# A change to a kernel

A Trainium2 kernel in raw Bass. Each change is traced through the code before it is run; then its result is given, and at the end why.

## The inputs

From the reference program:

~~~python
kernel_name = 'mk_seq_postln_d1_jaxref_r8_6c5482'
~~~

The reference program's inputs, by name, type and shape:

~~~text
L0_attn_x: float32 [32, 256, 128]
L0_attn_W_attn: float32 [384, 128]
L0_attn_W_proj: float32 [128, 128]
L0_attn_lora_attn_A: float32 [128, 64]
L0_attn_lora_attn_B: float32 [64, 384]
L0_attn_lora_proj_A: float32 [128, 64]
L0_attn_lora_proj_B: float32 [64, 128]
L0_attn_bn_gamma: float32 [384]
L0_attn_bn_beta: float32 [384]
L0_ffn_router_ln_scale: float32 [128]
L0_ffn_router_ln_bias: float32 [128]
L0_ffn_router_w: float32 [8, 128]
L0_ffn_router_b: float32 [8]
L0_ffn_expert_ln_scale: float32 [8, 128]
L0_ffn_expert_ln_bias: float32 [8, 128]
L0_ffn_w1: float32 [8, 512, 128]
L0_ffn_b1: float32 [8, 512]
L0_ffn_w2: float32 [8, 128, 512]
L0_ffn_b2: float32 [8, 128]
~~~

## The kernel

This version passes the check below. Parts that the changes do not touch are left out, as marked.

~~~python
from contextlib import ExitStack
import concourse.bass as bass
# ... lines 3 to 8 stand in the diff
ACT = mybir.ActivationFunctionType
AXX = mybir.AxisListType.X
P = 128
MASKED = -1e30
EPS_BN = 1e-5
EPS_POST = 1e-5
EPS_FFN = 1e-6
RSQRT_GUESS = float(0x5F3759DF)
RSQRT_OPS = 14
class Progress:
    def __init__(self, eng, sem):
        self.eng, self.sem, self.base, self.n = eng, sem, 0, 0
    def did(self, ins):
        ins.then_inc(self.sem, 1)
        self.n += 1
    def settle(self):
        self.eng.wait_ge(self.sem, self.base + self.n)
def wait(eng, sem, value):
    if isinstance(value, int) and value <= 0:
        return
    eng.wait_ge(sem, value)
def run_steps(eng, step, total, unroll, front, back, progress=None, per_step=0):
    loops = (total - front - back) // unroll
    for k in range(front):
        step(k, k % unroll, k // unroll, k)
    if loops:
        start = progress.n if progress else 0
        with eng.Fori(0, loops) as i:
            if progress:
                progress.base = eng.snap(i * (unroll * per_step))
            for j in range(front, front + unroll):
                step(eng.snap(i * unroll + j), j % unroll, eng.snap(i + j // unroll), None)
            if progress:
                assert progress.n - start == unroll * per_step, (progress.n - start, unroll * per_step)
        if progress:
            progress.base, progress.n = 0, start + loops * unroll * per_step
    for k in range(front + loops * unroll, total):
        step(k, k % unroll, k // unroll, k)
def build(nc, x, w_attn, w_proj, la_a, la_b, lp_a, lp_b, gamma, beta, r_ls, r_lb, r_w, r_b,
          e_ls, e_lb, w1, b1, w2, b2, out):
    NB, T, C = x.shape
    E, H, _ = w1.shape
    R = la_a.shape[1]
    HC = H // P
    NTOK = NB * T
    NT = NTOK // P
    TPB = T // P
    CAP = NTOK + P
    DUMMY = E * CAP
    NTILE = 2 * NT + E - 1 + 1
    NTILE += NTILE % 2
    assert C == P and TPB == 2
    queue = nc.dram_tensor("queue", [DUMMY + E * P, P], F32, kind="Internal").ap()
    yrows = nc.dram_tensor("yrows", [NTILE * P, P], F32, kind="Internal").ap()
    with ExitStack() as ctx:
        def sb(name, shape, dt=F32):
            return ctx.enter_context(nc.sbuf_tensor(name, shape, dt))
        def sem(name):
            return ctx.enter_context(nc.semaphore(name))
        bank = [ctx.enter_context(nc.psum_tensor(f"bank{i}", [P, 512], F32)) for i in range(8)]
        xT = sb("xT", [P, NTOK])
        x_all = sb("x_all", [P, NT, P])
        w1T = sb("w1T", [P, E, H])
# ... lines 72 to 78 stand in the diff
        late_used = [0]
        def late(shape):
            n, at = 1, late_used[0]
            for d in shape[1:]:
                n *= d
            late_used[0] += n
            assert late_used[0] <= NTOK
            names = "abcd"[:len(shape) - 1]
            return xT[:, at:at + n].rearrange(f"p ({' '.join(names)}) -> p {' '.join(names)}",
                                              **dict(zip(names, shape[1:])))
# ... lines 89 to 95 stand in the diff
        inv_c = sb("inv_c", [1, P])
        iota_e = sb("iota_e", [P, E])
        part = sb("part", [P, 1])
        one_col = sb("one_col", [P, 1])
        s_const, s_par, s_go = sem("s_const"), sem("s_par"), sem("s_go")
        s_pe, s_dve, s_act, s_pool = sem("s_pe"), sem("s_dve"), sem("s_act"), sem("s_pool")
        CH, RING = 4, 4
        NCH = NT // CH
        xin = sb("xin", [P, RING, CH, 132])
        s_xin = [sem(f"s_xin{i}") for i in range(RING)]
        s_t1, s_cp1 = sem("s_t1"), sem("s_cp1")
        s_ev = [sem("s_ev_act"), sem("s_ev_dve")]
# ... lines 108 to 125 left out
        bn_i = sb("bn_i", [P, 3], I32)
        wpmT = sb("wpmT", [P, P])
        wp2T = sb("wp2T", [P, P])
        tv_bc = sb("tv_bc", [P, P])
        MT = sb("MT", [P, P])
# ... lines 131 to 136 stand in the diff
        w1n = sb("w1n", [P, 2, HC, P])
        w2n = sb("w2n", [P, 2, H])
        b1r = sb("b1r", [1, 2, H])
        w1raw = sb("w1raw", [P, 2, H])
        l_bc = sb("l_bc", [P, 2, P])
        el_d = sb("el_d", [P, E])
        s_w = [sem("s_w0"), sem("s_w1")]
        s_w1t, s_w2t, s_w1c, s_w2c, s_lbc, s_w1f, s_w1o = [sem(n) for n in (
            "s_w1t", "s_w2t", "s_w1c", "s_w2c", "s_lbc", "s_w1f", "s_w1o")]
# ... lines 146 to 169 stand in the diff
            "s_xts", "s_z", "s_v", "s_zs", "s_vs", "s_sc", "s_mx", "s_p", "s_pt", "s_pts", "s_y", "s_xh",
            "s_xht", "s_xhts", "s_lg", "s_oh", "s_rk", "s_pos", "s_vv", "s_ln", "s_rr")]
        s_scat = [sem(f"s_scat{i}") for i in range(U)]
        cnt = sb("cnt", [P, E])
        tiles, incl, tb0 = sb("tiles", [P, E]), sb("incl", [P, E]), sb("tb0", [P, E])
        ebase = sb("ebase", [P, E])
# ... lines 176 to 179 left out
        kP_iota = sb("kP_iota", [P, NT])
        full = sb("full", [P, E, NT])
# ... lines 182 to 184 left out
        tab_row, tab_e = sb("tab_row", [1, NTILE], I32), sb("tab_e", [1, NTILE], I32)
        padp = sb("padp", [P, E], I32)
        padf = sb("padf", [P, E])
        ohs = late([P, NT * 2, E])
        yf = sb("yf", [P, NT * 2])
        gd = sb("gd", [P, NT])
        s_tot, s_tab, s_pad, s_padd, s_zero, s_gd, s_ge, s_gates = [sem(n) for n in (
            "s_tot", "s_tab", "s_pad", "s_padd", "s_zero", "s_gd", "s_ge", "s_gates")]
        XR = 4
# ... lines 194 to 204 left out
        acc = late([P, 2, TPB, P])
# ... lines 206 to 212 left out
        s_own_dve, s_own_pool = sem("s_own_dve"), sem("s_own_pool")
        def own_wait(eng, s_own):
            eng.sem_inc(s_own, 1)
# ... lines 216 to 218 left out
        def _(sp):
            def load_chunk(c, slot):
                sp.dma_start(xin[:, slot, :, 0:P], x_chunks[c]).then_inc(s_xin[slot], 16)
# ... lines 222 to 233 left out
            with sp.Fori(1, NCH // RING) as i:
                for j in range(RING):
                    sp.wait_ge(s_t1, i * RING + (j - RING + 1))
                    sp.wait_ge(s_cp1, i * RING + (j - RING + 1))
                    load_chunk(i * RING + j, j)
            wait(sp, s_const, 1)
            sp.dma_start(queue[DUMMY:DUMMY + E * P, :].rearrange("(a p) c -> p a c", p=P),
                         zeros[:, :].unsqueeze(1).to_broadcast([P, E, P])).then_inc(s_zero, 16)
            def load_expert(e, slot):
                wait(sp, s_w2t, e - 1)
                wait(sp, s_w1f, e - 1)
                sp.dma_start(w1n[:, slot], w1[e].rearrange("(k p) d -> p k d", p=P)).then_inc(s_w[slot], 16)
                sp.dma_start(w2n[:, slot], w2[e]).then_inc(s_w[slot], 16)
                sp.dma_start(b1r[:, slot], b1[e].unsqueeze(0)).then_inc(s_w[slot], 16)
# ... lines 248 to 252 left out
            for q in range(U):
                sp.wait_ge(s_scat[q], 16 * 2 * TPB * (NB // U))
# ... lines 255 to 257 left out
            def load_rows(j, slot):
                wait(sp, s_gt, j - XR + 1)
                row = sp.value_load(tab_row[0:1, bass.ds(j, 1)], min_val=0, max_val=DUMMY + (E - 1) * P)
                sp.dma_start(xg[:, slot], queue[bass.ds(row, P), :]).then_inc(s_xg[slot], 16)
            def ffn_step(k, slot, use, known):
                if known is None or known < NTILE:
                    load_rows(k, slot)
                if known is None or known >= 4:
                    j = k - 4
                    wait(sp, s_ys, j + 1)
                    sp.dma_start(yrows[bass.ds(j * P, P), :], ysb[:, slot]).then_inc(s_yo[slot], 16)
            run_steps(sp, ffn_step, NTILE + 4, XR, 4, 4)
            def store_step(b, slot, use, known):
                wait(sp, s_os, b + 1)
                sp.dma_start(out_v[b], osb[:, slot]).then_inc(s_out[slot], 16)
            run_steps(sp, store_step, NB, 4, 0, 0)
            for q in range(4):
                sp.wait_ge(s_out[q], 16 * (NB // 4))
        @block.gpsimd
        def _(pool):
# ... lines 278 to 283 stand in the diff
            for s in range(RING):
                pg.did(pool.memset(xin[:, s, :, P:P + 1], 1.0))
            pg.did(pool.memset(mask_b[:], 0.0))
            pg.did(pool.iota(iota_e[:], [[1, E]], base=0, channel_multiplier=0, allow_small_or_imprecise_dtypes=True))
            pg.did(pool.iota(e_iota[:], [[1, E + 1]], base=0, channel_multiplier=0, allow_small_or_imprecise_dtypes=True))
            pg.did(pool.iota(j_iota[:], [[1, NTILE]], base=0, channel_multiplier=0, allow_small_or_imprecise_dtypes=True))
            pg.did(pool.iota(kP_iota[:], [[P, NT]], base=0, channel_multiplier=0, allow_small_or_imprecise_dtypes=True))
            pg.did(pool.iota(part[:], [[0, 1]], base=0, channel_multiplier=1, allow_small_or_imprecise_dtypes=True))
            pg.did(pool.iota(ebase[:], [[CAP, E]], base=0, channel_multiplier=0, allow_small_or_imprecise_dtypes=True))
            pg.settle()
            pg.did(pool.affine_select(out=ident[:], in_=ones[:], pattern=[[-1, P]], compare_op=ALU.is_equal,
                                      fill=0.0, base=0, channel_multiplier=1))
            pg.did(pool.affine_select(out=ident_b[:], in_=ones_b[:], pattern=[[-1, P]], compare_op=ALU.is_equal,
# ... lines 297 to 304 stand in the diff
                for j in range(RING):
# ... lines 306 to 328 stand in the diff
                                        in_=zeros[:], in_offset=None).then_inc(s_padd, 16)
            for q in range(XR):
                n = len(range(q, NTILE, XR))
                pool.wait_ge(s_yo[q], 16 * n)
            def gather_step(b, q, use, known):
                s = q % 2
                wait(pool, s_comb, b - 1)
                pool.tensor_copy(yidx[:, s], ypos[:, bass.ds(b * TPB, TPB), :]).then_inc(s_yi, 1)
                wait(pool, s_yi, b + 1)
                own_wait(pool, s_own_pool)
                for t in range(TPB):
                    for c in range(2):
                        pool.indirect_dma_start(
                            out=gy[:, s, t, c, :], out_offset=None, in_=yrows,
                            in_offset=bass.IndirectOffsetOnAxis(yidx[:, s, t, c:c + 1], 0)).then_inc(s_gy[s], 16)
            run_steps(pool, gather_step, NB, 2, 2, 0)
        s_fold_pe, s_fold_dve = sem("s_fold_pe"), sem("s_fold_dve")
        @block.tensor
        def _(pe):
            mm, tr = pe.matmul, pe.transpose
# ... lines 349 to 354 left out
            def chunk_step(k, q, use, known):
                pe.wait_ge(s_xin[q], use * 16 + 16)
                wait(pe, s_ev[q % 2], use * 2 + q // 2)
                for t in range(CH):
                    tr(bank[q % 2][:, t * P:(t + 1) * P], xin[:, q, t, 0:P], ident[:])
                for t in range(CH):
                    last = mm(gram, xin[:, q, t, 0:P], xin[:, q, t, 0:P + 1], start=False, stop=False)
                last.then_inc(s_t1, 1)
            run_steps(pe, chunk_step, NCH, RING, RING, 0)
            gram_zero(False)
            def round_opens(r):
                wait(pe, s_fold_dve, r)
            pe.wait_ge(s_par, 16 * N_PARAM)
            for h in range(2):
                pe.wait_ge(s_ev[h], NCH // 2)
            tr(bank[0][0:R, 0:P], aA[:], ident[:])
            tr(bank[0][0:R, P:2 * P], pA[:], ident[:]).then_inc(s_fold_pe, 1)
# ... lines 372 to 375 left out
            mm(bank[3][0:1, 0:P], cov[:, P:P + 1], ident[:], start=True, stop=True).then_inc(s_fold_pe, 1)
# ... lines 377 to 380 left out
            mm(bank[2][:, P:2 * P], wp[:], wpmT[:], start=True, stop=True).then_inc(s_fold_pe, 1)
# ... lines 382 to 384 left out
            for g in range(3):
                last = mm(bank[1][:, g * (P + 1):(g + 1) * (P + 1)], wmT[:, g * P:(g + 1) * P], cov[:],
                          start=True, stop=True)
            last.then_inc(s_fold_pe, 1)
            round_opens(4)
            mm(bank[2][:, 0:P], wn[:, 0, :], wn[:, 1, :], start=True, stop=True)
            mm(bank[2][:, P:P + 1], wn[:, 1, :], bn[:, 2, 0:1], start=True, stop=True)
            mm(bank[3][:, 0:P], wn[:, 2, :], wp2T[:], start=True, stop=True)
            mm(bank[3][:, P:2 * P], tv_bc[:], wp2T[:], start=True, stop=True)
            mm(bank[3][:, 2 * P:2 * P + E], rl_bc[:], rwT[:], start=True, stop=False)
            mm(bank[3][:, 2 * P:2 * P + E], inv_c[:], rb[:], start=False, stop=True).then_inc(s_fold_pe, 1)
            round_opens(5)
            def expert_step(e, q, use, known):
                pe.wait_ge(s_w[q], use * 48 + 48)
                wait(pe, s_w1c, e - 1)
                wait(pe, s_w2c, e - 1)
                for h in range(HC):
                    last = tr(bank[q][:, h * P:(h + 1) * P], w1n[:, q, h, :], ident[:])
                last.then_inc(s_w1t, 1)
                for h in range(HC):
                    last = tr(bank[2 + q][:, h * P:(h + 1) * P], w2n[:, q, h * P:(h + 1) * P], ident[:])
                last.then_inc(s_w2t, 1)
                pe.wait_ge(s_w1c, e + 1)
                pe.wait_ge(s_lbc, e + 1)
                wait(pe, s_w1o, e - 1)
                mm(bank[4 + q][:], l_bc[:, q, :], w1raw[:, q, :], start=True, stop=False)
                mm(bank[4 + q][:], inv_c[:], b1r[:, q, :], start=False, stop=True).then_inc(s_w1f, 1)
# ... lines 412 to 450 stand in the diff
                    wait(pe, s_p, b - 1)
                    sc = bank[2 + s]
                    mm(sc[:, 0:P], ident_b[:], mask_b[:], start=True, stop=False)
                    mm(sc[:, 0:P], zT[:, s, 0:P], xTs[:, s, 0:P], start=False, stop=True)
                    mm(sc[:, P:2 * P], zT[:, s, P:T], xTs[:, s, 0:P], start=True, stop=True)
# ... lines 456 to 480 stand in the diff
                    pe.wait_ge(s_xg[q], use * 16 + 16)
                    wait(pe, s_gts, k - 1)
                    tr(bank[q % 2][:, 0:P], xg[:, q, :], ident[:]).then_inc(s_gt, 1)
                if known is None or 0 <= known - 1 < NTILE:
# ... lines 485 to 488 left out
                    for h in range(HC):
                        last = mm(bank[2 + s][:, h * P:(h + 1) * P], w1c[:, s, h * P:(h + 1) * P], xgT[:, s, :],
                                  start=True, stop=True)
                    last.then_inc(s_h, 1)
                if known is None or 0 <= known - 2 < NTILE:
                    j, s = k - 2, q % 2
                    e = pe.value_load(tab_e[0:1, bass.ds(j, 1)], min_val=0, max_val=E - 1)
                    pe.wait_ge(s_hs, j + 1)
                    wait(pe, s_ys, j - 1)
                    for h in range(HC):
                        last = mm(bank[4 + s][:, 0:P], hs[:, s, h, :],
                                  w2T[:, bass.ds(e, 1), h, :].rearrange("p a d -> p (a d)"),
                                  start=(h == 0), stop=(h == HC - 1))
                    last.then_inc(s_yy, 1)
            run_steps(pe, ffn_step, NTILE + 2, XR, 4, 2)
        @block.scalar
        def _(act):
            def cp(out_, in_, bias=0.0):
                return act.activation(out_, in_, ACT.Identity, bias=bias)
            act.wait_ge(s_const, 1)
            with act.Fori(0, NCH // 2) as i:
                act.wait_ge(s_t1, i * 2 + 1)
                cp(xT[:, bass.ds(i * (2 * CH * P), CH * P)], bank[0][:]).then_inc(s_ev[0], 1)
            def expert_step(e, q, use, known):
                act.wait_ge(s_w1t, e + 1)
                wait(act, s_w1o, e - 1)
                cp(w1raw[:, q, :], bank[q][:]).then_inc(s_w1c, 1)
# ... lines 516 to 538 stand in the diff
                    wait(act, s_pt, b - 1)
                    wait(act, s_vv, b - 1)
                    act.activation(pr[:, s, 0, :], bank[2 + s][:, 0:P], ACT.Exp, bias=nmax[:, s, 0:1],
                                   accum_out=rsum[:, s, 0:1])
                    act.activation(pr[:, s, 1:3, :].rearrange("p t c -> p (t c)"), bank[2 + s][:, P:3 * P], ACT.Exp,
# ... lines 544 to 555 stand in the diff
                if known is None or known < NTILE:
                    act.wait_ge(s_gt, k + 1)
                    wait(act, s_h, k - 1)
                    cp(xgT[:, q % 2, :], bank[q % 2][:, 0:P], bias=one_col[:]).then_inc(s_gts, 1)
                if known is None or 0 <= known - 1 < NTILE:
# ... lines 561 to 564 left out
            run_steps(act, ffn_step, NTILE + 1, 2, 4, 1)
        @block.vector
        def _(v):
            pg = Progress(v, s_dve)
            def op(ins):
                pg.did(ins)
            def rsqrt(out_, in_, t_i, t_f):
                op(v.tensor_scalar(t_i, in_.bitcast(I32), 1, None, ALU.logical_shift_right))
                pg.settle()
                op(v.tensor_scalar(out_.bitcast(I32), t_i, -1.0, RSQRT_GUESS, ALU.mult, ALU.add))
# ... lines 575 to 585 left out
            with v.Fori(0, NCH // 2) as i:
                v.wait_ge(s_t1, i * 2 + 2)
                v.tensor_copy(xT[:, bass.ds(i * (2 * CH * P) + CH * P, CH * P)], bank[1][:]).then_inc(s_ev[1], 1)
# ... lines 589 to 594 left out
            v.sem_inc(s_fold_dve, 1)
# ... lines 596 to 602 left out
            v.sem_inc(s_fold_dve, 1)
# ... lines 604 to 609 left out
            v.sem_inc(s_fold_dve, 1)
# ... lines 611 to 624 left out
            op(v.tensor_scalar(bn[:, 0, :], bn[:, 0, :], EPS_BN, None, ALU.add))
            pg.settle()
            rsqrt(bn[:, 1, :], bn[:, 0, :], bn_i[:], bn[:, 3, :])
            op(v.tensor_tensor(bn[:, 1, :], bn[:, 1, :], gb[:, 0, :], ALU.mult))
            pg.settle()
            op(v.tensor_tensor(bn[:, 3, :], proj[:, :, P], bn[:, 1, :], ALU.mult))
            pg.settle()
            op(v.tensor_tensor(bn[:, 2, :], gb[:, 1, :], bn[:, 3, :], ALU.subtract))
            pg.settle()
            op(v.tensor_scalar(bn[:, 1:3, 0:1], bn[:, 1:3, 0:1], float(C) ** -0.5, None, ALU.mult))
            pg.settle()
            for g in range(3):
                op(v.tensor_scalar(wn[:, g, :], wn[:, g, :], bn[:, 1, g:g + 1], None, ALU.mult))
            op(v.tensor_scalar(tv_bc[:], ones[:], bn[:, 2, 2:3], None, ALU.mult))
            pg.settle()
            v.sem_inc(s_fold_dve, 1)
            v.wait_ge(s_fold_pe, 5)
            op(v.tensor_copy(MT[:], bank[2][:, 0:P]))
            op(v.tensor_copy(u_z[:], bank[2][:, P:P + 1]))
            op(v.tensor_copy(wvvT[:], bank[3][:, 0:P]))
# ... lines 645 to 652 stand in the diff
                v.tensor_scalar(l_bc[:, q, :], ones[:], el_d[:, bass.ds(e, 1)], None, ALU.mult).then_inc(s_lbc, 1)
                v.wait_ge(s_w1f, e + 1)
                v.scalar_tensor_tensor(out=w1T[:, bass.ds(e, 1), :].rearrange("p a h -> p (a h)"),
# ... lines 656 to 752 stand in the diff
            op(v.tensor_copy(padp[:], padf[:]))
            op(v.tensor_tensor(full[:], cnt[:].unsqueeze(2).to_broadcast([P, E, NT]),
                               kP_iota[:].unsqueeze(1).to_broadcast([P, E, NT]), ALU.is_gt))
            pg.settle()
            v.sem_inc(s_pad, 1)
            op(v.tensor_reduce(tiles[:], full[:], AXX, ALU.add))
            pg.settle()
            op(v.tensor_tensor_scan(out=incl[:], data0=ones[:, 0:E], data1=tiles[:], initial=0.0,
                                    op0=ALU.mult, op1=ALU.add))
            pg.settle()
            op(v.tensor_tensor(tb0[:], incl[:], tiles[:], ALU.subtract))
            op(v.tensor_scalar(shift[:, E:E + 1], incl[:, E - 1:E], -float(P), float(DUMMY), ALU.mult, ALU.add))
            pg.settle()
            op(v.scalar_tensor_tensor(out=shift[:, 0:E], in0=tb0[:], scalar=-float(P), in1=ebase[:],
                                      op0=ALU.mult, op1=ALU.add))
            op(v.tensor_tensor(cmp[:], j_iota[:].unsqueeze(2).to_broadcast([1, NTILE, E]),
                               incl[0:1, :].unsqueeze(1).to_broadcast([1, NTILE, E]), ALU.is_ge))
            pg.settle()
            op(v.tensor_reduce(ej[:], cmp[:], AXX, ALU.add))
# ... lines 772 to 784 left out
            def late_routing():
# ... lines 786 to 793 left out
                op(v.tensor_tensor(ypos[:].rearrange("p t k -> p (t k)"), pos_all[:].rearrange("p t k -> p (t k)"),
                                   yf[:], ALU.subtract))
                op(v.tensor_tensor(gates[:, :, 1], gates[:, :, 1], gates[:, :, 0], ALU.mult))
# ... lines 797 to 800 left out
            def ffn_step(k, q, use, known):
                if known is None or known < NTILE:
                    e = v.value_load(tab_e[0:1, bass.ds(k, 1)], min_val=0, max_val=E - 1)
                    wait(v, s_h, k - 1)
                    v.tensor_copy(w1c[:, q % 2, :], w1T[:, bass.ds(e, 1), :].rearrange("p a h -> p (a h)")
                                  ).then_inc(s_w1s, 1)
                if known is None or 0 <= known - 2 < NTILE:
                    j, s, slot = k - 2, q % 2, (q - 2) % XR
                    e = v.value_load(tab_e[0:1, bass.ds(j, 1)], min_val=0, max_val=E - 1)
                    v.wait_ge(s_yy, j + 1)
                    wait(v, s_yo[slot], (use if q >= 2 else use - 1) * 16)
                    v.tensor_tensor(ysb[:, slot, :], bank[4 + s][:, 0:P],
                                    b2_bc[:, bass.ds(e, 1), :].rearrange("p a c -> p (a c)"), ALU.add
                                    ).then_inc(s_ys, 1)
# ... lines 815 to 825 stand in the diff
                    pg.settle()
                v.sem_inc(s_comb, 1)
                for t in range(TPB):
                    op(v.bn_stats(st7[:, t, :], acc[:, s, t, :]))
                pg.settle()
                own_wait(v, s_own_dve)
                for t in range(TPB):
                    op(v.bn_aggr(mv7[:, t, :], st7[:, t, :]))
                pg.settle()
                op(v.tensor_scalar(v7[:], mv7[:, :, 1], EPS_POST, None, ALU.add))
                pg.settle()
                rsqrt(r7[:], v7[:], t7i[:], t7[:])
                wait(v, s_out[q], use * 16)
# ... lines 839 to 845 stand in the diff
def kernel(**inputs):
    import numpy as np
    import concourse.bacc as bacc
# ... lines 849 to 860 left out
~~~

## The check

Each version is built for the chip and then run in the instruction-level simulator with its race detector on. The run must end, and the outputs must be finite and agree with the reference within bounds. A version can fail by a data race, a semaphore race, a deadlock, NaN or inf, wrong values, a read of memory that it has not written, or a refusal by the build. The simulator fills memory that was never written with NaN and refuses most reads of bytes that still belong to an earlier tile. The race detector takes semaphore waits and drains, with what follows from them, as order. Queue order serves between TensorE's matmuls and transposes, except in the row-tile case below; on another engine it does not order a compute instruction's write after an earlier compute instruction's read, whatever the distance. It also counts as data races, when nothing orders them, two engines on one PSUM bank and 32-partition quadrant, reads included; two matmuls from different row tiles of one tiling mode into one bank and quadrant; and two Pool instructions in which different Q7 cores both read or both write the same 16 partitions, the cores being counted from each operand's start partition. A wait on an engine's compute instruction covers its earlier compute instructions. Most reads of SBUF or PSUM bytes last written under another tensor's name are refused, padding included.

## Change 1, to the kernel above

~~~diff
--- before.py
+++ after.py
@@ -3,6 +3,7 @@
 from concourse import mybir
 F32 = mybir.dt.float32
 BF16 = mybir.dt.bfloat16
+F16 = mybir.dt.float16
 I32 = mybir.dt.int32
 U32 = mybir.dt.uint32
 ALU = mybir.AluOpType
@@ -72,7 +73,7 @@
         w2T = sb("w2T", [P, E, HC, P])
         b2_bc = sb("b2_bc", [P, E, P])
         oh_all = sb("oh_all", [P, NT, 2, E])
-        pos_all = sb("pos_all", [P, NT, 2])
+        pos_all = sb("pos_all", [P, NT, 2], I32)
         lg_all = sb("lg_all", [P, NT, 2])
         gates = sb("gates", [P, NT, 2])
         ypos = sb("ypos", [P, NT, 2], I32)
@@ -89,7 +90,9 @@
         ident = sb("ident", [P, P])
         ident_b = sb("ident_b", [P, P], BF16)
         mask_b = sb("mask_b", [P, P], BF16)
-        before = sb("before", [P, P])
+        before = sb("before", [P, P], F16)
+        not_before = sb("not_before", [P, P], F16)
+        ones_h = sb("ones_h", [P, P], F16)
         ones = sb("ones", [P, P])
         ones_b = sb("ones_b", [P, P], BF16)
         zeros = sb("zeros", [P, P])
@@ -131,6 +134,8 @@
         u_z = sb("u_z", [P, 1])
         wvvT = sb("wvvT", [P, P])
         cv = sb("cv", [P, P])
+        cv3 = sb("cv3", [P, P], BF16)
+        cvp = sb("cvp", [P, 3, P], BF16)
         rl_bc = sb("rl_bc", [P, P])
         rl_d = sb("rl_d", [P, 1])
         RW = sb("RW", [P, E])
@@ -146,24 +151,22 @@
         U = 4
         xTs = sb("xTs", [P, 2, T])
         zT = sb("zT", [P, 2, T])
-        vs = sb("vs", [P, 2, TPB, P])
+        vs = sb("vs", [P, U, TPB, P])
         nmax, rsum, rinv = sb("nmax", [P, 2, TPB]), sb("rsum", [P, 2, TPB]), sb("rinv", [P, TPB])
         pr = sb("pr", [P, 2, 3, P])
         prT = sb("prT", [P, 2, 3, P])
-        x1 = sb("x1", [P, TPB, P])
-        st6, mv = sb("st6", [P, TPB, 6]), sb("mv", [P, TPB, 2])
+        st6, mv = sb("st6", [P, TPB, 6]), sb("mv", [P, 2, TPB, 2])
         vv = sb("vv", [P, 2, 2, TPB])
         lnv = sb("lnv", [P, 2, 2, TPB])
-        rr = sb("rr", [P, 2, 2, TPB])
+        rr_all = sb("rr_all", [P, NB, 2, TPB])
         xh = sb("xh", [P, U, TPB, P])
         xhT = sb("xhT", [P, 2, TPB, P])
         mx8 = sb("mx8", [P, TPB, 8])
         ix8 = sb("ix8", [P, TPB, 8], U32)
-        m_sum = sb("m_sum", [P, 2, TPB, E])
-        run = sb("run", [P, 2, TPB, E])
+        m_sum = sb("m_sum", [P, 2, TPB, E], F16)
+        base_h = sb("base_h", [P, TPB, E], F16)
         ohc = sb("ohc", [P, TPB, 2, E])
         ohr = sb("ohr", [P, TPB, 2, E])
-        posf = sb("posf", [P, TPB, 2])
         pos_i = sb("pos_i", [P, U, TPB, 2], I32)
         (s_xts, s_z, s_v, s_zs, s_vs, s_sc, s_mx, s_p, s_pt, s_pts, s_y, s_xh, s_xht, s_xhts,
          s_lg, s_oh, s_rk, s_pos, s_vv, s_ln, s_rr) = [sem(n) for n in (
@@ -278,6 +281,10 @@
             pg = Progress(pool, s_pool)
             pg.did(pool.memset(ones[:], 1.0))
             pg.did(pool.memset(ones_b[:], 1.0))
+            pg.did(pool.memset(ones_h[:], 1.0))
+            pg.did(pool.memset(cv3[:], 0.0))
+            pg.did(pool.iota(base_h[:], [[0, TPB], [CAP // P, E]], base=0, channel_multiplier=0,
+                             allow_small_or_imprecise_dtypes=True))
             pg.did(pool.memset(zeros[:], 0.0))
             pg.did(pool.memset(inv_c[:], 1.0 / C))
             pg.did(pool.memset(one_col[:], 1.0))
@@ -297,8 +304,10 @@
                                       fill=0.0, base=0, channel_multiplier=1))
             pg.did(pool.affine_select(out=mask_b[:], in_=mask_b[:], pattern=[[-1, P]], compare_op=ALU.is_ge,
                                       fill=MASKED, base=0, channel_multiplier=1))
-            pg.did(pool.affine_select(out=before[:], in_=ones[:], pattern=[[1, P]], compare_op=ALU.is_gt,
+            pg.did(pool.affine_select(out=before[:], in_=ones_h[:], pattern=[[1, P]], compare_op=ALU.is_gt,
                                       fill=0.0, base=0, channel_multiplier=-1))
+            pg.did(pool.affine_select(out=not_before[:], in_=ones_h[:], pattern=[[-1, P]], compare_op=ALU.is_ge,
+                                      fill=0.0, base=0, channel_multiplier=1))
             pg.settle()
             pool.sem_inc(s_const, 1)
             with pool.Fori(0, NCH // RING) as i:
@@ -306,23 +315,15 @@
                     pool.wait_ge(s_xin[j], i * 16 + 16)
                     pool.tensor_copy(x_all[:, bass.ds(i * (RING * CH) + j * CH, CH), :],
                                      xin[:, j, :, 0:P]).then_inc(s_cp1, 1)
-            pool.wait_ge(s_ev[0], NCH // 2)
-            pool.wait_ge(s_ev[1], NCH // 2)
-            def attend_step(k, q, use, known):
-                s = q % 2
-                if known is None or known < NB:
-                    wait(pool, s_sc, k - 1)
-                    pool.tensor_copy(xTs[:, s, :], xT[:, bass.ds(k * T, T)]).then_inc(s_xts, 1)
-                if known is None or known >= 3:
-                    b, bq = k - 3, (q - 3) % U
-                    wait(pool, s_pos, b + 1)
-                    own_wait(pool, s_own_pool)
-                    for t in range(TPB):
-                        for c in range(2):
-                            pool.indirect_dma_start(
-                                out=queue, out_offset=bass.IndirectOffsetOnAxis(pos_i[:, bq, t, c:c + 1], 0),
-                                in_=xh[:, bq, t, :], in_offset=None).then_inc(s_scat[bq], 16)
-            run_steps(pool, attend_step, NB + 3, U, 3, 4)
+            def scatter_step(b, q, use, known):
+                wait(pool, s_pos, b + 1)
+                own_wait(pool, s_own_pool)
+                for t in range(TPB):
+                    for c in range(2):
+                        pool.indirect_dma_start(
+                            out=queue, out_offset=bass.IndirectOffsetOnAxis(pos_i[:, q, t, c:c + 1], 0),
+                            in_=xh[:, q, t, :], in_offset=None).then_inc(s_scat[q], 16)
+            run_steps(pool, scatter_step, NB, U, 0, 0)
             pool.wait_ge(s_pad, 1)
             for e in range(E):
                 pool.indirect_dma_start(out=queue, out_offset=bass.IndirectOffsetOnAxis(padp[:, e:e + 1], 0),
@@ -412,39 +413,30 @@
             run_steps(pe, expert_step, E, 2, 2, 0)
             pe.wait_ge(s_w2c, E)
             pe.wait_ge(s_w1o, E)
+            pe.wait_ge(s_fold_dve, 5)
+            tally = bank[7][:, 0:TPB * E]
+            def add(t, weights, m, **kw):
+                return mm(bank[7][:, t * E:(t + 1) * E], weights[:], m, skip_group_check=True, **kw)
+            mm(tally, ones_h[:], base_h[:].rearrange("p t e -> p (t e)"), start=True, stop=False,
+               skip_group_check=True)
+            def rank_rest(s):
+                for t in range(TPB):
+                    add(t, not_before, m_sum[:, s, t, :], start=False, stop=False)
+                return add(0, ones_h, m_sum[:, s, 1, :], start=False, stop=False)
+            def z_and_v(b, s, q):
+                pe.wait_ge(s_xts, b + 1)
+                wait(pe, s_zs, b)
+                mm(bank[0][:, 0:T], MT[:], xTs[:, s, :], start=True, stop=True).then_inc(s_z, 1)
+                wait(pe, s_vs, b)
+                for t in range(TPB):
+                    o = bank[1][:, t * P:(t + 1) * P]
+                    mm(o, ones_b[:], cv3[:], start=True, stop=False)
+                    last = mm(o, xTs[:, s, t * P:(t + 1) * P], wvvT[:], start=False, stop=True)
+                last.then_inc(s_v, 1)
             def attend_step(k, q, use, known):
-                has = [known is None or 0 <= known - d < NB for d in range(3)]
-                if has[2]:
-                    b, s = k - 2, q % 2
-                    pe.wait_ge(s_xh, b + 1)
-                    wait(pe, s_xhts, b)
-                    for t in range(TPB):
-                        last = tr(bank[6][:, t * P:(t + 1) * P], xh[:, (q - 2) % U, t, :], ident[:])
-                    last.then_inc(s_xht, 1)
-                if has[0]:
-                    b, s = k, q % 2
-                    pe.wait_ge(s_xts, b + 1)
-                    wait(pe, s_zs, b)
-                    mm(bank[0][:, 0:T], MT[:], xTs[:, s, :], start=True, stop=True).then_inc(s_z, 1)
-                    wait(pe, s_vs, b)
-                    for t in range(TPB):
-                        last = mm(bank[1][:, t * P:(t + 1) * P], xTs[:, s, t * P:(t + 1) * P], wvvT[:],
-                                  start=True, stop=True)
-                    last.then_inc(s_v, 1)
-                if has[2]:
-                    b, s = k - 2, q % 2
-                    pe.wait_ge(s_xhts, b + 1)
-                    wait(pe, s_pos, b)
-                    for t in range(TPB):
-                        last = mm(bank[7][:, t * E:(t + 1) * E], xhT[:, s, t, :], RW[:], start=True, stop=True)
-                    last.then_inc(s_lg, 1)
-                if has[1]:
-                    b, s = k - 1, (q - 1) % 2
-                    pe.wait_ge(s_p, b + 1)
-                    wait(pe, s_pts, b)
-                    for n in range(3):
-                        last = tr(bank[4][:, n * P:(n + 1) * P], pr[:, s, n, :], ident[:])
-                    last.then_inc(s_pt, 1)
+                has = {d: known is None or 0 <= known - d < NB for d in (-1, 0, 1, 2, 3)}
+                if known == 0:
+                    z_and_v(0, 0, 0)
                 if has[0]:
                     b, s = k, q % 2
                     pe.wait_ge(s_zs, b + 1)
@@ -456,25 +448,51 @@
                     mm(sc[:, 2 * P:3 * P], ident_b[:], mask_b[:], start=True, stop=False)
                     mm(sc[:, 2 * P:3 * P], zT[:, s, P:T], xTs[:, s, P:T], start=False,
                        stop=True).then_inc(s_sc, 1)
+                if has[3]:
+                    b, s = k - 3, (q - 3) % 2
+                    pe.wait_ge(s_xhts, b + 1)
+                    for t in range(TPB):
+                        last = mm(bank[6][:, T + t * E:T + (t + 1) * E], xhT[:, s, t, :], RW[:],
+                                  start=True, stop=True)
+                    last.then_inc(s_lg, 1)
+                if has[1]:
+                    b, s = k - 1, (q - 1) % 2
+                    pe.wait_ge(s_p, b + 1)
+                    wait(pe, s_pts, b)
+                    for n in range(3):
+                        last = tr(bank[4][:, n * P:(n + 1) * P], pr[:, s, n, :], ident[:])
+                    last.then_inc(s_pt, 1)
+                if has[-1]:
+                    z_and_v(k + 1, (q + 1) % 2, q + 1)
+                if has[3]:
+                    b, s = k - 3, (q - 3) % 2
+                    pe.wait_ge(s_oh, b + 1)
+                    wait(pe, s_pos, b)
+                    if known is None or known > 3:
+                        rank_rest(1 - s)
+                    add(0, before, m_sum[:, s, 0, :], start=False, stop=False)
+                    add(1, ones_h, m_sum[:, s, 0, :], start=False, stop=False)
+                    add(1, before, m_sum[:, s, 1, :], start=False, stop=False).then_inc(s_rk, 1)
                 if has[1]:
                     b, s = k - 1, (q - 1) % 2
                     pe.wait_ge(s_pts, b + 1)
                     pe.wait_ge(s_vs, b + 1)
                     wait(pe, s_vv, b)
-                    mm(bank[5][:, 0:P], prT[:, s, 0, :], vs[:, s, 0, :], start=True, stop=True)
-                    mm(bank[5][:, P:T], prT[:, s, 1, :], vs[:, s, 0, :], start=True, stop=False)
-                    mm(bank[5][:, P:T], prT[:, s, 2, :], vs[:, s, 1, :], start=False, stop=True).then_inc(s_y, 1)
+                    v0, v1 = vs[:, (q - 1) % U, 0, :], vs[:, (q - 1) % U, 1, :]
+                    mm(bank[5][:, 0:P], prT[:, s, 0, :], v0, start=True, stop=True)
+                    mm(bank[5][:, P:T], prT[:, s, 1, :], v0, start=True, stop=False)
+                    mm(bank[5][:, P:T], prT[:, s, 2, :], v1, start=False, stop=True).then_inc(s_y, 1)
                 if has[2]:
-                    b, s = k - 2, q % 2
-                    pe.wait_ge(s_oh, b + 1)
+                    b = k - 2
+                    pe.wait_ge(s_xh, b + 1)
+                    wait(pe, s_xhts, b)
+                    wait(pe, s_oh, b)
                     for t in range(TPB):
-                        o = bank[7][:, (TPB + t) * E:(TPB + t + 1) * E]
-                        mm(o, before[:], m_sum[:, s, t, :], start=True, stop=False)
-                        last = mm(o, ones[:], run[:, s, t, :], start=False, stop=True)
-                    last.then_inc(s_rk, 1)
-            run_steps(pe, attend_step, NB + 2, U, 4, 2)
+                        last = tr(bank[6][:, t * P:(t + 1) * P], xh[:, (q - 2) % U, t, :], ident[:])
+                    last.then_inc(s_xht, 1)
+            run_steps(pe, attend_step, NB + 3, U, 5, 3)
             pe.wait_ge(s_pos, NB)
-            mm(bank[0][:, 0:E], ones[:], run[:, NB % 2, 0, :], start=True, stop=True).then_inc(s_tot, 1)
+            rank_rest((NB - 1) % 2).then_inc(s_tot, 1)
             pe.wait_ge(s_tab, 1)
             def ffn_step(k, q, use, known):
                 if known is None or known < NTILE:
@@ -516,23 +534,38 @@
                 act.wait_ge(s_w2t, e + 1)
                 cp(w2T[:, bass.ds(e, 1), :, :].rearrange("p a h d -> p (a h d)"), bank[2 + q][:]).then_inc(s_w2c, 1)
             run_steps(act, expert_step, E, 2, 2, 0)
+            act.preload_act_table_set("natural_log_exp_and_others")
+            for h in range(2):
+                act.wait_ge(s_ev[h], NCH // 2)
+            act.wait_ge(s_fold_dve, 5)
+            def copy_xT(b, s):
+                wait(act, s_sc, b - 1)
+                cp(xTs[:, s, :], xT[:, bass.ds(b * T, T)]).then_inc(s_xts, 1)
+            def copy_z_v(b, q):
+                act.wait_ge(s_z, b + 1)
+                wait(act, s_sc, b - 1)
+                cp(zT[:, q % 2, :], bank[0][:, 0:T], bias=u_z[:]).then_inc(s_zs, 1)
+                act.wait_ge(s_v, b + 1)
+                wait(act, s_y, b - U + 1)
+                cp(vs[:, q % U].rearrange("p t c -> p (t c)"), bank[1][:, 0:T]).then_inc(s_vs, 1)
             def attend_step(k, q, use, known):
-                has = [known is None or 0 <= known - d < NB for d in range(3)]
-                if has[2]:
-                    b, s = k - 2, q % 2
+                has = {d: known is None or 0 <= known - d < NB for d in (-2, -1, 0, 1, 2, 3)}
+                if known == 0:
+                    copy_xT(0, 0)
+                    copy_xT(1, 1)
+                    copy_z_v(0, 0)
+                if has[3]:
+                    b, s = k - 3, (q - 3) % 2
                     act.wait_ge(s_xht, b + 1)
                     wait(act, s_lg, b - 1)
                     cp(xhT[:, s].rearrange("p t c -> p (t c)"), bank[6][:, 0:T], bias=one_col[:]).then_inc(s_xhts, 1)
-                if has[0]:
-                    b, s = k, q % 2
-                    act.wait_ge(s_z, b + 1)
-                    wait(act, s_sc, b - 1)
-                    cp(zT[:, s, :], bank[0][:, 0:T], bias=u_z[:]).then_inc(s_zs, 1)
-                if has[1]:
-                    b, s = k - 1, (q - 1) % 2
-                    act.wait_ge(s_pt, b + 1)
-                    wait(act, s_y, b - 1)
-                    cp(prT[:, s].rearrange("p t c -> p (t c)"), bank[4][:, 0:3 * P]).then_inc(s_pts, 1)
+                if has[2]:
+                    b, s = k - 2, q % 2
+                    act.wait_ge(s_vv, b + 1)
+                    act.activation(lnv[:, s], vv[:, s], ACT.Ln).then_inc(s_ln, 1)
+                    act.wait_ge(s_ln, b + 1)
+                    act.activation(rr_all[:, bass.ds(b, 1), :, :].rearrange("p a n t -> p (a n) t"), lnv[:, s], ACT.Exp,
+                                   scale=-0.5).then_inc(s_rr, 1)
                 if has[0]:
                     b, s = k, q % 2
                     act.wait_ge(s_mx, b + 1)
@@ -544,12 +577,14 @@
                                    bias=nmax[:, s, 1:2], accum_out=rsum[:, s, 1:2]).then_inc(s_p, 1)
                 if has[1]:
                     b, s = k - 1, (q - 1) % 2
-                    act.wait_ge(s_vv, b + 1)
-                    act.activation(lnv[:, s], vv[:, s], ACT.Ln).then_inc(s_ln, 1)
-                    act.wait_ge(s_ln, b + 1)
-                    wait(act, s_xh, b - 1)
-                    act.activation(rr[:, s], lnv[:, s], ACT.Exp, scale=-0.5).then_inc(s_rr, 1)
-            run_steps(act, attend_step, NB + 2, U, 4, 2)
+                    act.wait_ge(s_pt, b + 1)
+                    wait(act, s_y, b - 1)
+                    cp(prT[:, s].rearrange("p t c -> p (t c)"), bank[4][:, 0:3 * P]).then_inc(s_pts, 1)
+                if has[-1]:
+                    copy_z_v(k + 1, q + 1)
+                if has[-2]:
+                    copy_xT(k + 2, q % 2)
+            run_steps(act, attend_step, NB + 3, U, 5, 3)
             act.wait_ge(s_gd, 1)
             act.activation(gates[:, :, 1], gd[:], ACT.Exp).then_inc(s_ge, 1)
             def ffn_step(k, q, use, known):
@@ -645,8 +680,14 @@
             op(v.tensor_copy(cv[:], bank[3][:, P:2 * P]))
             op(v.scalar_tensor_tensor(out=RW[:], in0=rwT[:], scalar=rls[:], in1=bank[3][:, 2 * P:2 * P + E],
                                       op0=ALU.mult, op1=ALU.add))
-            op(v.tensor_scalar(run[:, 0, 0, :], ebase[:], 1.0 / P, None, ALU.mult))
-            pg.settle()
+            pg.settle()
+            for n in range(3):
+                op(v.tensor_copy(cvp[:, n, :], cv[:]))
+                pg.settle()
+                op(v.tensor_copy(cv3[32 * n:32 * n + 1, :], cvp[32 * n:32 * n + 1, n, :]))
+                if n < 2:
+                    op(v.tensor_tensor(cv[:], cv[:], cvp[:, n, :], ALU.subtract))
+                pg.settle()
             v.sem_inc(s_fold_dve, 1)
             def expert_step(e, q, use, known):
                 wait(v, s_w1f, e - 1)
@@ -656,97 +697,79 @@
                                        in0=w1raw[:, q, :], scalar=els[:, bass.ds(e, 1)], in1=bank[4 + q][:],
                                        op0=ALU.mult, op1=ALU.add).then_inc(s_w1o, 1)
             run_steps(v, expert_step, E, 2, 2, 0)
-            cv_b = cv[:].unsqueeze(1).to_broadcast([P, TPB, P])
-            lgb = bank[7][:, 0:TPB * E].rearrange("p (t e) -> p t e", e=E)
-            rkb = bank[7][:, TPB * E:2 * TPB * E].rearrange("p (t e) -> p t e", e=E)
+            lgb = bank[6][:, T:T + TPB * E].rearrange("p (t e) -> p t e", e=E)
+            rkb = bank[7][:, 0:TPB * E].rearrange("p (t e) -> p t e", e=E)
             def attend_step(k, q, use, known):
-                has = [known is None or 0 <= known - d < NB for d in range(3)]
-                if has[2]:
-                    b, s = k - 2, q % 2
-                    oh = oh_all[:, bass.ds(b * TPB, TPB), :, :]
-                    v.wait_ge(s_lg, b + 1)
-                    own_wait(v, s_own_dve)
-                    for t in range(TPB):
-                        op(v.max(mx8[:, t, :], lgb[:, t, :]))
-                    pg.settle()
-                    own_wait(v, s_own_dve)
-                    for t in range(TPB):
-                        op(v.max_index(ix8[:, t, :], mx8[:, t, :], lgb[:, t, :]))
-                    op(v.tensor_copy(lg_all[:, bass.ds(b * TPB, TPB), :], mx8[:, :, 0:2]))
-                    pg.settle()
-                    op(v.tensor_tensor(ohc[:], iota_e[:].unsqueeze(1).to_broadcast([P, TPB * 2, E]),
-                                       ix8[:, :, 0:2].unsqueeze(3).to_broadcast([P, TPB, 2, E]), ALU.is_equal))
-                    pg.settle()
-                    op(v.tensor_tensor(m_sum[:, s], ohc[:, :, 0, :], ohc[:, :, 1, :], ALU.add))
-                    op(v.tensor_copy(oh, ohc[:]))
-                    pg.settle()
-                    op(v.tensor_tensor(run[:, s, 1, :], run[:, s, 0, :], m_sum[:, s, 0, :], ALU.add))
-                    pg.settle()
-                    wait(v, s_rk, b)
-                    v.tensor_tensor(run[:, 1 - s, 0, :], run[:, s, 1, :], m_sum[:, s, 1, :],
-                                    ALU.add).then_inc(s_oh, 1)
+                has = {d: known is None or 0 <= known - d < NB for d in range(4)}
                 if has[0]:
                     b, s = k, q % 2
-                    v.wait_ge(s_v, b + 1)
-                    wait(v, s_y, b - 1)
-                    v.tensor_tensor(vs[:, s], bank[1][:, 0:T].rearrange("p (t c) -> p t c", c=P), cv_b,
-                                    ALU.add).then_inc(s_vs, 1)
                     v.wait_ge(s_sc, b + 1)
                     wait(v, s_p, b - 1)
                     v.tensor_reduce(nmax[:, s, 0:1], bank[2 + s][:, 0:P], AXX, ALU.max, negate=True)
                     v.tensor_reduce(nmax[:, s, 1:2], bank[2 + s][:, P:3 * P], AXX, ALU.max,
                                     negate=True).then_inc(s_mx, 1)
+                if has[3]:
+                    b, s = k - 3, (q - 3) % 2
+                    v.wait_ge(s_lg, b + 1)
+                    own_wait(v, s_own_dve)
+                    for t in range(TPB):
+                        op(v.max(mx8[:, t, :], lgb[:, t, :]))
+                    pg.settle()
+                    own_wait(v, s_own_dve)
+                    for t in range(TPB):
+                        op(v.max_index(ix8[:, t, :], mx8[:, t, :], lgb[:, t, :]))
+                    op(v.tensor_copy(lg_all[:, bass.ds(b * TPB, TPB), :], mx8[:, :, 0:2]))
+                    pg.settle()
+                    op(v.tensor_tensor(ohc[:], iota_e[:].unsqueeze(1).to_broadcast([P, TPB * 2, E]),
+                                       ix8[:, :, 0:2].unsqueeze(3).to_broadcast([P, TPB, 2, E]), ALU.is_equal))
+                    pg.settle()
+                    v.tensor_tensor(m_sum[:, s], ohc[:, :, 0, :], ohc[:, :, 1, :], ALU.add).then_inc(s_oh, 1)
+                    op(v.tensor_copy(oh_all[:, bass.ds(b * TPB, TPB), :, :], ohc[:]))
+                if has[2]:
+                    b, slot = k - 2, (q - 2) % U
+                    v.wait_ge(s_rr, b + 1)
+                    wait(v, s_scat[slot], (use if q >= 2 else use - 1) * (16 * 2 * TPB))
+                    for t in range(TPB):
+                        last = v.tensor_scalar(
+                            xh[:, slot, t, :], x_all[:, bass.ds(b * TPB + t, 1), :].rearrange("p a c -> p (a c)"),
+                            mv[:, q % 2, t, 0:1], rr_all[:, bass.ds(b, 1), 1, t], ALU.subtract, ALU.mult)
+                    last.then_inc(s_xh, 1)
                 if has[1]:
-                    b, s, slot = k - 1, (q - 1) % 2, (q - 1) % U
+                    b, s = k - 1, (q - 1) % 2
                     v.wait_ge(s_y, b + 1)
                     op(v.reciprocal(rinv[:], rsum[:, s, :]))
                     pg.settle()
                     for t in range(TPB):
-                        op(v.scalar_tensor_tensor(
-                            out=x1[:, t, :], in0=bank[5][:, t * P:(t + 1) * P], scalar=rinv[:, t:t + 1],
-                            in1=x_all[:, bass.ds(b * TPB + t, 1), :].rearrange("p a c -> p (a c)"),
-                            op0=ALU.mult, op1=ALU.add))
-                    pg.settle()
-                    for t in range(TPB):
-                        op(v.bn_stats(st6[:, t, :], x1[:, t, :]))
+                        row = x_all[:, bass.ds(b * TPB + t, 1), :].rearrange("p a c -> p (a c)")
+                        op(v.scalar_tensor_tensor(out=row, in0=bank[5][:, t * P:(t + 1) * P], scalar=rinv[:, t:t + 1],
+                                                  in1=row, op0=ALU.mult, op1=ALU.add))
                     pg.settle()
                     own_wait(v, s_own_dve)
                     for t in range(TPB):
-                        op(v.bn_aggr(mv[:, t, :], st6[:, t, :]))
-                    pg.settle()
-                    op(v.tensor_scalar(vv[:, s, 0, :], mv[:, :, 1], EPS_POST, None, ALU.add))
-                    v.tensor_scalar(vv[:, s, 1, :], mv[:, :, 1], 1.0 + EPS_FFN, EPS_POST * EPS_FFN, ALU.mult,
+                        op(v.bn_stats(st6[:, t, :], x_all[:, bass.ds(b * TPB + t, 1), :].rearrange("p a c -> p (a c)")))
+                    pg.settle()
+                    own_wait(v, s_own_dve)
+                    for t in range(TPB):
+                        op(v.bn_aggr(mv[:, s, t, :], st6[:, t, :]))
+                    pg.settle()
+                    op(v.tensor_scalar(vv[:, s, 0, :], mv[:, s, :, 1], EPS_POST, None, ALU.add))
+                    v.tensor_scalar(vv[:, s, 1, :], mv[:, s, :, 1], 1.0 + EPS_FFN, EPS_POST * EPS_FFN, ALU.mult,
                                     ALU.add).then_inc(s_vv, 1)
-                if has[2]:
-                    b = k - 2
+                if has[3]:
+                    b = k - 3
                     v.wait_ge(s_rk, b + 1)
                     op(v.tensor_tensor(ohr[:], ohc[:], rkb.unsqueeze(2).to_broadcast([P, TPB, 2, E]), ALU.mult))
                     pg.settle()
-                    op(v.tensor_reduce(posf[:], ohr[:], AXX, ALU.add))
-                    pg.settle()
-                    op(v.tensor_copy(pos_all[:, bass.ds(b * TPB, TPB), :], posf[:]))
-                    v.tensor_copy(pos_i[:, (q - 2) % U], posf[:]).then_inc(s_pos, 1)
-                if has[1]:
-                    b, s, slot = k - 1, (q - 1) % 2, (q - 1) % U
-                    v.wait_ge(s_rr, b + 1)
-                    for t in range(TPB):
-                        op(v.tensor_scalar(x_all[:, bass.ds(b * TPB + t, 1), :].rearrange("p a c -> p (a c)"),
-                                           x1[:, t, :], mv[:, t, 0:1], rr[:, s, 0, t:t + 1], ALU.subtract, ALU.mult))
-                    wait(v, s_scat[slot], scat_need(use, q))
-                    for t in range(TPB):
-                        last = v.tensor_scalar(xh[:, slot, t, :], x1[:, t, :], mv[:, t, 0:1], rr[:, s, 1, t:t + 1],
-                                               ALU.subtract, ALU.mult)
-                    last.then_inc(s_xh, 1)
-            def scat_need(use, q):
-                r = use - 1 if q == 0 else use
-                return r * (16 * 2 * TPB)
-            PER_STEP = 9 + 8 + 3 + 2
-            run_steps(v, attend_step, NB + 2, U, 5, 2, progress=pg, per_step=PER_STEP)
+                    with nc.allow_low_precision(reason="whole numbers below 2**24"):
+                        op(v.tensor_reduce(pos_all[:, bass.ds(b * TPB, TPB), :], ohr[:], AXX, ALU.add))
+                        v.tensor_reduce(pos_i[:, (q - 3) % U], ohr[:], AXX, ALU.add).then_inc(s_pos, 1)
+            PER_STEP = 7 + 8 + 2
+            run_steps(v, attend_step, NB + 3, U, 6, 3, progress=pg, per_step=PER_STEP)
             op(v.tensor_tensor(gd[:], lg_all[:, :, 1], lg_all[:, :, 0], ALU.subtract))
             pg.settle()
             v.sem_inc(s_gd, 1)
             v.wait_ge(s_tot, 1)
-            ends = bank[0][:, 0:E]
+            ends = bank[7][:, 0:E]
             op(v.tensor_scalar(padf[:], ends, part[:], None, ALU.add))
             op(v.tensor_tensor(cnt[:], ends, ebase[:], ALU.subtract))
             pg.settle()
@@ -815,11 +838,14 @@
             run_steps(v, ffn_step, NTILE + 2, XR, 6, 2)
             def comb_step(b, q, use, known):
                 s = q % 2
+                for t in range(TPB):
+                    op(v.tensor_scalar(acc[:, s, t, :], x_all[:, bass.ds(b * TPB + t, 1), :].rearrange("p a c -> p (a c)"),
+                                       rr_all[:, bass.ds(b, 1), 0, t], None, ALU.mult))
+                pg.settle()
                 v.wait_ge(s_gy[s], (use * 2 + q // 2) * 64 + 64)
                 for c in range(2):
                     for t in range(TPB):
-                        base = x_all[:, bass.ds(b * TPB + t, 1), :].rearrange("p a c -> p (a c)") if c == 0 \
-                            else acc[:, s, t, :]
+                        base = acc[:, s, t, :]
                         op(v.scalar_tensor_tensor(
                             out=acc[:, s, t, :], in0=gy[:, s, t, c, :],
                             scalar=gates[:, bass.ds(b * TPB + t, 1), c], in1=base, op0=ALU.mult, op1=ALU.add))
@@ -839,7 +865,7 @@
                 v.tensor_scalar(osb[:, q, 0, :], acc[:, s, 0, :], mv7[:, 0, 0:1], r7[:, 0:1], ALU.subtract, ALU.mult)
                 v.tensor_scalar(osb[:, q, 1, :], acc[:, s, 1, :], mv7[:, 1, 0:1], r7[:, 1:2], ALU.subtract,
                                 ALU.mult).then_inc(s_os, 1)
-            run_steps(v, comb_step, NB, 4, 4, 0, progress=pg, per_step=9 + RSQRT_OPS)
+            run_steps(v, comb_step, NB, 4, 4, 0, progress=pg, per_step=11 + RSQRT_OPS)
 NAMES = ("x", "W_attn", "W_proj", "lora_attn_A", "lora_attn_B", "lora_proj_A", "lora_proj_B", "bn_gamma", "bn_beta")
 FFN_NAMES = ("router_ln_scale", "router_ln_bias", "router_w", "router_b", "expert_ln_scale", "expert_ln_bias",
              "w1", "b1", "w2", "b2")
~~~

### Trace

1. The diff, hunk by hunk.
   - F16 added. `pos_all` becomes I32. `before` becomes F16; `not_before`, `ones_h`, `cv3`, `cvp` are new.
   - `vs` gets U=4 slots, `mv` 2 slots, `rr_all` holds all NB blocks. `x1`, `run`, `posf` go; `m_sum` is F16, `base_h` is new.
   - Pool: new memsets, an iota and a select; the xT copy and the `s_ev` waits leave it, and `scatter_step` stays.
   - PE: `tally` in bank 7, logits in bank 6 columns T onward, `cv3` added in bank 1.
   - ACT: takes the xT copy and the v copy, and Ln/Exp one step later.
   - DVE: `cv3` built in the fold; `attend_step` reordered; `x_all` updated in place; ends read from bank 7; comb scales `x_all` by `rr_all`.

2. Trip bounds. NB is a multiple of 4 (the store waits use NB//4). PE and ACT: total NB+3, front 5, back 3, so loops = (NB-5)//4 and the last loop k is NB-4. There k+2 = NB-2 is valid, and the first loop k=5 gives k-3=2. DVE: front 6, loops (NB-6)//4, last k = NB-3. `known is None` never runs a missing stage.

3. Progress count. has[3]: 2 max, 2 max_index, lg copy, ohc, oh_all = 7. has[1]: reciprocal, 2, 2, 2, 1 = 8. Tail: ohr, pos_all = 2. PER_STEP is 17, as written. Comb: 9 plus two scalings = 11. Both asserts hold.

4. Rank arithmetic. `base_h` is e*(CAP/P); summed by `ones_h` over 128 rows it gives e*CAP, the old base. `before[k,m]` is 1 for k<m and `not_before` for k>=m, so the two add to ones. For t=0 the tally is base plus earlier rows; t=1 adds all of t=0 plus its own earlier rows. `rank_rest` brings both to base+sum0+sum1. At the end t=0 holds e*CAP plus the count, which the old `ends` held. Operands are both F16, 0/1 values, sums in fp32: exact. F16 is exact for whole numbers to 2048, which e*(NT+1) meets at plausible sizes (7*129=903).

5. Does any `first_mm` clear the tally's bits? The Trainium skill's PSUM page says that `start` clears the whole bank on the quadrants written. After the tally matmul only `start=False` adds go to bank 7; logits moved to bank 6. The bits persist.

6. Bank 7 ordering. DVE reads `rkb` after `s_rk`; the next PE adds follow `wait(pe, s_pos, b)`, and `s_pos` is raised after the ohr read settled. The last `rank_rest` follows `s_pos` NB and raises `s_tot` before `ends`. No two engines meet there.

7. Bank 6: can DVE's logits read meet PE's transposes or ACT's read? Step k=5: logits of block 2 follow `s_xhts` 3, so ACT has read. DVE reads them and raises `s_oh` 3 after settled max_index. Transposes of block 3 wait `s_oh` >= 3. ACT reads block 3 only after `s_xht` 4. The three engines take turns.

8. `m_sum[s]` is read by PE for block b at step b+3 and again in `rank_rest` at step b+4. DVE rewrites it at step b+5. At step b+4 DVE waited `s_rk` >= b+2, whose matmul follows the `rank_rest`. Ordered.

9. Slots. xTs: `copy_xT(b)` waits `s_sc` b-1, and PE's z and v matmuls of block b-2 precede that sc. zT has the same wait. vs: `wait(act, s_y, b - U + 1)` covers the block four back. vv: DVE waited `s_rr` for the preceding block, after the Ln that read this slot. lnv: the preceding block's `s_ln` wait covers the older Exp. rsum: `s_vv` b-1. mv: xh of block k-2 reads slot q%2; the next write there is a step later, past settles.

10. `s_scat` in DVE: step 6 has q=2, use=1, block 4, slot 0: waits 64, one full earlier use (2*TPB DMAs of 16). Step 8 has q=0, use=2: (2-1)*64 for block 6 in slot 2, right. `pos_i` at step b+3 falls after that wait.

11. Removing Pool's xT copy also removed a chain: formerly `s_xts` put DVE's `x_all` accesses after Pool's chunk copies. What orders them now? SP reloads wait `s_cp1`, up to NCH-4, so chunks 0 to 3 reach DVE through `s_xin` and `s_t1` if NCH is at least 8; these are blocks 0 to 7. From step 6 DVE waits `s_scat` before its has[1] access to block 5. Those scatters come from Pool after all its copies and after `own_wait(pool, s_own_pool)`. The two ranges overlap, so late blocks are covered by the scatter chain. Printed lines leave this ordered.

12. `cv3`: rows 0, 32, 64 hold the three bf16 parts of `cv`, the rest zeros from Pool's memset before `s_const`. All rows of `cv` are equal since `tv_bc` is a broadcast. `ones_b.T @ cv3` gives the sum in every output row, then the fp32 product is added. Each copy stays on its own partition, starting at a quadrant edge. The settles close each round. PE reads it after `s_fold_dve` 5.

13. Normalisation moved: comb forms `x_all*rr` without subtracting the mean. The dropped term is one constant per row, and the later `bn_aggr` mean removes it, leaving the variance unchanged. Values hold. The scaling settles before the adds; `acc` reads of block b-2 are covered by settles of block b-1. `acc` lies in xT, whose last reader, ACT, precedes `s_tot` through `s_xts` and PE.

14. Deadlock, step k. PE sc needs zs from ACT's step k-1. ACT's xhT copy needs xht from PE's step k-1, Ln needs vv from DVE's step k-1, Exp needs nmax, first on DVE. PE pt needs `s_p` k, from ACT's step k-1; z_and_v(k+1) needs `s_xts` k+2, raised by ACT at k-1. DVE has[3] needs lg, already earlier on PE; xh needs rr, before Exp on ACT; y needs prT, after pt. k=0: ACT copies xT 0 and 1 first, so z_and_v(1) runs. No cycle.

15. Legality. Pool touches SBUF only. The reduces to I32 sit in `allow_low_precision`. `pos_all` I32 minus fp32 `yf` is computed in fp32, whole numbers below 2^24. Two engines' new operands start at partition 0 otherwise. `preload_act_table_set` names a set that the Trainium skill lists with exp and ln. Net growth is about 3 KiB and the total cannot be formed.

16. No fault follows. The riskiest access is DVE's in-place `x_all` update without Pool's old chain, closed by the `s_scat` wait and SP's `s_cp1` waits. The forecast is that the version passes, with residual doubt about left-out lines and builder calls.

Verdict before the run: it passes the check (chance of passing: 77 in 100).

### Result

The version failed with a data race.

~~~text
RaceCondition: Single-core race (core 0)
READ(x_all) without proper synchronization with prior op WRITE(x_all) which is Pool instruction #42, but this READ is only synchronized with Pool instructions through #41.
Prior Instruction I-455 :  PL TensorCopy out=[dt.float32@x_all_set:R[Pool_tmp_460][[8192, 128], [1, 512]]] in=[dt.float32@xin_set:[[2112, 128], [132, 4], [1, 128]]]  update:S[s_cp1]++1
Current Instruction I-3099 : DVE TensorScalarPtr out=[dt.float32@x_all_set:R[DVE_tmp_3097][[8192, 128], [1, 128]]] in=[dt.float32@bank5_set:[[512, 128], [1, 128]], dt.float32@rinv_set:[[2, 128], [1, 1]], dt.float32@x_all_set:R[DVE_tmp_3097][[8192, 128], [1, 128]]] op0=AluOpType.mult reverse0=False op1=AluOpType.add reverse1=False apply_transpose=False is_tensor_scalar_addr=False is_scalar_tensor_tensor=True is_tensor_tensor_scan=False negate_second_output=False  update:S[s_dve]++1
~~~

## Trying a fix

The message has DVE's read of `x_all` in the in-place `scalar_tensor_tensor` reach Pool only through #41, while Pool's #42, a chunk copy raising `s_cp1`, wrote it. Step 11 dismissed this. The row of 8192 gives NT = 64, NCH = 16. SP's last reload waits for `s_cp1` at 12, so `s_t1` carries at most twelve copies; #42 is likely the thirteenth. The scatter chain carries no printed wait on `s_cp1`: Pool issues scatters behind its copies in queue order only. The deleted Pool `attend_step`, whose xT copy raised `s_xts`, had carried it; that copy's move to ACT set the fault off. A repair must order all sixteen copies, each before DVE's first access to what it wrote. One wait ahead of `attend_step` also covers the `bn_stats`, `xh` and `comb_step` reads.

~~~diff
--- before.py
+++ after.py
@@ -698,4 +698,5 @@
                                        op0=ALU.mult, op1=ALU.add).then_inc(s_w1o, 1)
             run_steps(v, expert_step, E, 2, 2, 0)
+            v.wait_ge(s_cp1, NCH)
             lgb = bank[6][:, T:T + TPB * E].rearrange("p (t e) -> p t e", e=E)
             rkb = bank[7][:, 0:TPB * E].rearrange("p (t e) -> p t e", e=E)
~~~

`s_cp1` ends at NCH, so the wait counts every chunk copy before any DVE access to `x_all`. It adds no cycle: the copies need SP loads and PE chunks, which need only DVE's earlier xT evacuation. No Progress count changes and no space is added. The remaining risk is a second fault further on, in the reordered attention steps or the combine, which the first race hid; the printed waits there trace clean. Chance of passing: 83 in 100.

The patched version passed the check.

The run confirms that ordering every chunk copy before DVE's first `x_all` access closes the race, and that no second fault showed; the patched version was not run on a chip. It does not confirm that #42 is the thirteenth copy. "which need only DVE's earlier xT evacuation" leaves out ACT's share, `s_ev[0]`. The patch cures the fault; its one wait also holds back blocks 0 to 23, whose copies SP's reload waits already ordered. The same wait in Pool before `scatter_step` is another place, untested.

## Why change 1 failed

By the check's rule, a wait on an engine's compute instruction covers its earlier compute instructions. Before the change PE waited on `s_xts`, which Pool raised after the copies, and DVE waited on `s_y`, so these lines were ordered. A scatter's `s_scat` is raised by a DMA, not by a Pool engine instruction, and it did not carry the copies.

Chip harm is unclear and not run. The Trainium skill's GPSIMD page says that completion gates only what waits on the instruction's semaphore and that Q7 cores are not mutually ordered. Yet Pool issues the scatters that DVE waits on after the copies, and how long a copy could lag behind them is not known.

The trace in hindsight. Step 11 found the right place, the lost Pool chain, and then closed it wrongly: "late blocks are covered by the scatter chain." It assumed that a scatter's completion proves Pool's earlier copies complete because Pool issues it afterwards. What precedes the scatters in `scatter_step` is a wait on `s_pos` and `own_wait`, whose printed line is `eng.sem_inc(s_own, 1)`. No printed line there waits for a copy, and the message shows that it did not carry the copies.

Its count for SP was right: the `s_cp1` waits reach NCH-4. That left four chunks, eight blocks, resting on the scatter alone. Step 16 repeated the error by naming this access as the riskiest and closing it with the same `s_scat` wait.

To carry over. When a change moves a copy to another engine, list which earlier writes of the old engine its semaphore also covered, and find for each a chain of waits, or a drain, that begins at its completion; a DMA's semaphore can be part of it where the DMA's issue waited for the write, as SP's reloads waited on `s_cp1`. A later DMA from the same queue, issued with no such wait, did not count here.
